# A change to a kernel

A Trainium2 kernel in raw Bass. Each change is traced through the code before it is run; then its result is given, and at the end why.

## The inputs

From the reference program:

~~~python
kernel_name = 'mk_adaln_attn_ffn_d1_seqx_r8_682e4a'
~~~

The reference program's inputs, by name, type and shape:

~~~text
x: float32 [4, 256, 256]
fside_BxSxS_0: float32 [4, 256, 256]
cond_512: float32 [4, 64]
L0_cond_w: float32 [256]
L0_cond_u: float32 [256]
L0_attn_w_qkv: float32 [768, 256]
L0_attn_b_qkv: float32 [768]
L0_attn_w_out: float32 [256, 256]
L0_attn_b_out: float32 [256]
L0_cond2_w: float32 [256]
L0_cond2_u: float32 [256]
L0_ffn_W_up: float32 [1024, 256]
L0_ffn_W_gate: float32 [1024, 256]
L0_ffn_W_down: float32 [256, 1024]
~~~

## The kernel

This version passes the check below. Parts that the changes do not touch are left out, as marked.

~~~python
import math
from contextlib import ExitStack
import concourse.bass as bass
from concourse import mybir
from concourse.alu_op_type import AluOpType as ALU
ACT = mybir.ActivationFunctionType
AX = mybir.AxisListType
F32 = mybir.dt.float32
F16 = mybir.dt.float16
BF16 = mybir.dt.bfloat16
P = 128
B, T, C = 4, 256, 256
TD = 64
H, HD = 16, 16
E = 1024
CT = C // P
QT = T // P
ET = E // P
EG = 2
NG = ET // EG
CW = CT * T
HP = H // 2
NJ = HP // CT
NT = 6
PAIR = 2 * HD
SOFTMAX_SCALE = HD ** -0.5
CLAMP = 30.0
EXP_CLAMP = math.exp(CLAMP)
DEN_MIN = 1e-8
QUANT_EPS = 1e-8
X_SCALE = 16.0
ROUND = 1.5 * 2 ** 23
MASKED = -1e30
STACK = 64
ROW_MAX = STACK - 1
HALF_ONES = 0x3C003C00
V_W, V_U, V_BQ, V_BK, V_BO, V_BV, V_COLS = 0, 4, 8, 10, 12, 14, 16
def build(nc, x_d, k_d, cond_d, vec_d, wqkv_d, wo_d, wup_d, wgate_d, wdown_d, out_d):
    with ExitStack() as ctx:
        def sb(name, shape, dt=F32):
            return ctx.enter_context(nc.sbuf_tensor(name, shape, dt))
        def sem(name):
            return ctx.enter_context(nc.semaphore(name))
        x_t = sb("x_t", [P, B, CT, T])
# ... lines 45 to 50 left out
        w_tern = [sb(f"w_tern{i}", [P, 2048], F16) for i in range(3)]
# ... lines 52 to 93 left out
        out_scale = sb("out_scale", [P, 1])
        gd_scale = sb("gd_scale", [P, 1])
        silu = sb("silu", [P, 2, T])
        hid = sb("hid", [P, 2, EG, T])
        hid_hi = sb("hid_hi", [P, 2, EG, T], F16)
        hid_lo = sb("hid_lo", [P, 2, EG, T], F16)
        wide = [ctx.enter_context(nc.psum_tensor(f"wide{i}", [P, 2, 512], F32)) for i in range(2)]
        attn_ps = ctx.enter_context(nc.psum_tensor("attn_ps", [P, QT, 512], F32))
        acc_ps = ctx.enter_context(nc.psum_tensor("acc_ps", [P, CT, T], F32))
        turn_ps = ctx.enter_context(nc.psum_tensor("turn_ps", [P, CT, T], F32))
# ... lines 104 to 136 left out
        rowlog_done, rowrec_done, heads_t_done, proj_done, x1_done = (
            sem(n) for n in ("rowlog_done", "rowrec_done", "heads_t_done", "proj_done", "x1_done"))
        tanh1_done, x2_done, x2hi_done, x2lo_done = (
            sem(n) for n in ("tanh1_done", "x2_done", "x2hi_done", "x2lo_done"))
        abs_done, abs_total, bo_total, bo_done, scale_done, inv_done, scaled_done, tern_done = (
            sem(n) for n in ("abs_done", "abs_total", "bo_total", "bo_done", "scale_done", "inv_done",
                             "scaled_done", "tern_done"))
        negx_exp, x_log, tanhx_done, silu_done = (
            sem(n) for n in ("negx_exp", "x_log", "tanhx_done", "silu_done"))
        ug_done, hid_done, hidhi_done, hidlo_done, down_done, y_done, y_out_in = (
            sem(n) for n in ("ug_done", "hid_done", "hidhi_done", "hidlo_done",
                             "down_done", "y_done", "y_out_in"))
        last_hi, last_lo = (sem(n) for n in ("last_hi", "last_lo"))
        tail_exp, tail_log = (sem(n) for n in ("tail_exp", "tail_log"))
        def tail_bank(e):
            return wide[e // 2 % 2][:, e % 2, :]
        def tokens_of(tile, h):
            return tile[:, :, h * P:(h + 1) * P]
        def pair(ap):
            return ap.rearrange("p (a b) -> p a b", a=CT)
        SPREAD = ((0, 0), (1, 0), (0, 1))
        def flat(ap):
            return ap.rearrange("p a b -> p (a b)")
        def wait_key_exp(engine, b):
            engine.wait_ge(ek_done if b < 2 else ek_exp, b + 1)
        def by_dma(c, b):
            return b >= 2 if c == 0 else b < B - 1
        def wait_extra_added(engine, c, b):
            if by_dma(c, b):
                engine.wait_ge(extra_in[c], 16 * (b - 1 if c == 0 else b + 1))
            else:
                engine.wait_ge(fwd_extra[c], b + 1 if c == 0 else 1)
        def wait_summed(engine, c, b):
            if by_dma(c, b):
                engine.wait_ge(sum_in[c], 16 * (b - 1 if c == 0 else b + 1))
            else:
                engine.wait_ge(sum_done[c], b + 1 if c == 0 else 1)
        def wait_extra_exp(engine, c, b):
            engine.wait_ge(ex_done[c] if b < 2 - c else ex_exp[c], b + 1)
        block = ctx.enter_context(nc.Block())
        @block.sync
        def _(sp):
            sp.dma_start(k_t[:, 0], k_d[:, 0]).then_inc(k_in0, 16)
            sp.dma_start(x_t[:, 0], x_d[:, 0]).then_inc(x_in0, 16)
            sp.dma_start(wqkv[:, :, :], wqkv_d).then_inc(wqkv_in, 16)
            sp.dma_start(k_t[:, 1:B], k_d[:, 1:B]).then_inc(k_in, 16)
            sp.dma_start(x_t[:, 1:B], x_d[:, 1:B]).then_inc(x_in, 16)
            for i, w_d in enumerate((wup_d, wgate_d, wdown_d)):
                sp.dma_start(w_raw[i][:, :], w_d).then_inc(w_in[i], 16)
            sp.dma_start(wo[:, :, :], wo_d).then_inc(wo_in, 16)
            sp.wait_ge(zeros_q, 2)
            for b in range(B):
                stack = stacks[b % 2]
                sp.wait_ge(stack_ones, b % 2 + 1)
                if b >= 2:
                    sp.wait_ge(score_t_done, NT * (b - 1))
                for side in (1, 0):
                    sp.wait_ge(hi_done[side], b + 1)
                    for r, parts in enumerate(SPREAD):
                        if parts[side] == 0:
                            sp.dma_start(stack[r::4, side, :, :], halves[:, side, 0, :, :]).then_inc(stack_in, 16)
                    sp.wait_ge(lo_done[side], b + 1)
                    for r, parts in enumerate(SPREAD):
                        if parts[side] == 1:
                            sp.dma_start(stack[r::4, side, :, :], halves[:, side, 1, :, :]).then_inc(stack_in, 16)
                sp.wait_ge(neg_done, b + 1)
                sp.dma_start(stack[ROW_MAX::STACK, 0, :, :], neg_max[:, :]).then_inc(max_row_in, 16)
                if b:
                    sp.wait_ge(y_done, b)
                    sp.dma_start(out_d[:, b - 1], x_t[:, b - 1]).then_inc(y_out_in, 16)
            sp.wait_ge(y_done, B)
            sp.dma_start(out_d[:, B - 1], x_t[:, B - 1]).then_inc(y_out_in, 16)
            sp.wait_ge(y_out_in, 16 * B)
        @block.gpsimd
        def _(pool):
            def values_of_keys(b):
                wait_key_exp(pool, b)
                nc.gpsimd.tensor_tensor(ek[b % 3][:, 0, :], ek[b % 3][:, 1, :], flat(k_t[:, b]),
                                        ALU.mult).then_inc(ekv_done, 1)
            def extra_products(c, b):
                wait_extra_exp(pool, c, b)
                nc.gpsimd.tensor_tensor(extra[c][:, 0, :], extra[c][:, 1, :], flat(k_t[:, b]),
                                        ALU.mult).then_inc(prod_done[c], 1)
            def send_extra(c, b):
                pool.wait_ge(prod_done[c], b + 1)
                pool.wait_ge(fwd_done[c], 4 * b + 4)
                pool.dma_start(fwd[c][:, :, :], extra[c][:, :, :], accum_op=ALU.add).then_inc(extra_in[c], 16)
            def send_backward(c, b):
                wait_extra_added(pool, c, b)
                pool.wait_ge(bwd_done[c], 4 * b + 4)
                pool.dma_start(fwd[c][:, :, :], bwd[c][:, :, :], accum_op=ALU.add).then_inc(sum_in[c], 16)
            def bound_keys():
                pool.wait_ge(k_in, 16)
                nc.gpsimd.tensor_scalar(k_top[:, :, :], k_t[:, 2:B].rearrange("p b c t -> p b (c t)"), CLAMP, None,
                                        ALU.min).then_inc(k_top_done, 1)
            def bound_sums(c):
                for ct in range(CT):
                    u = V_U + 2 * c + ct
                    nc.gpsimd.tensor_scalar(uk_top[c][:, :, ct * T:(ct + 1) * T], k_t[:, 2 - c:B, ct, :],
                                            vec[:, u:u + 1], CLAMP, ALU.add, ALU.min).then_inc(uk_top_done[c], 1)
            def low_hidden(b, g):
                pool.wait_ge(hidhi_done, (NG - 1) * b + g + 1)
                if g >= 2:
                    pool.wait_ge(down_done, NG * b + g - 1)
                nc.gpsimd.tensor_tensor(hid_lo[:, g % 2], hid[:, g % 2], hid_hi[:, g % 2],
                                        ALU.subtract).then_inc(hidlo_done, 1)
# ... lines 243 to 297 left out
            def log_and_exp():
                nc.scalar.preload_act_table_set("natural_log_exp_and_others")
            def key_exp(b):
                if b >= 3:
                    act.wait_ge(fwd_done[1], 4 * (b - 2))
                    act.wait_ge(bwd_done[1], 4 * (b - 2))
                if b >= 2:
                    act.wait_ge(k_top_done, 1)
                nc.scalar.activation(ek[b % 3][:, 1, :], flat(k_t[:, b]) if b < 2 else k_top[:, b - 2, :],
                                     ACT.Exp).then_inc(ek_exp, 1)
            def extra_exp(c, b):
                if b:
                    wait_extra_added(act, c, b - 1)
                if b >= 2 - c:
                    act.wait_ge(uk_top_done[c], CT)
                    nc.scalar.activation(extra[c][:, 1, :], uk_top[c][:, b - 2 + c, :], ACT.Exp).then_inc(ex_exp[c], 1)
                    return
                for ct in range(CT):
                    u = V_U + 2 * c + ct
                    ex = nc.scalar.activation(extra[c][:, 1, ct * T:(ct + 1) * T], k_t[:, b, ct, :], ACT.Exp,
                                              bias=vec[:, u:u + 1])
                ex.then_inc(ex_exp[c], 1)
            def first_reciprocal(c, b):
                act.wait_ge(den_done[c], b + 1)
                nc.scalar.activation(rec[c][:, :], fwd[c][:, 1, :], ACT.Ln).then_inc(log_done[c], 1)
                act.wait_ge(log_done[c], b + 1)
                nc.scalar.activation(rec[c][:, :], rec[c][:, :], ACT.Exp, scale=-1.0).then_inc(rec_done[c], 1)
            def sigmoid_x(b):
                nc.scalar.activation(sig_x[:, b, :], flat(x_t[:, b]), ACT.Exp, scale=-1.0).then_inc(negx_exp, 1)
                act.wait_ge(negx_exp, b + 1)
                nc.scalar.activation(sig_x[:, b, :], sig_x[:, b, :], ACT.Ln, bias=1.0).then_inc(x_log, 1)
                act.wait_ge(x_log, b + 1)
                nc.scalar.activation(sig_x[:, b, :], sig_x[:, b, :], ACT.Exp, scale=-1.0).then_inc(sigx_done, 1)
            def sigmoid_x_by_tanh(b):
                nc.scalar.activation(sig_x[:, b, :], flat(x_t[:, b]), ACT.Tanh, scale=0.5).then_inc(tanhx_done, 1)
                act.wait_ge(tanhx_done, b - 1)
                nc.scalar.activation(sig_x[:, b, :], sig_x[:, b, :], ACT.Copy, scale=0.5,
                                     bias=0.5).then_inc(sigx_done, 1)
            def high_halves(b, side):
                bias, bank = ((V_BQ, acc_ps), (V_BK, turn_ps))[side]
                act.wait_ge(qk_done[side], b + 1)
                if b:
                    act.wait_ge(stack_in, 32 * len(SPREAD) * b)
                for ct in range(CT):
                    hi = nc.scalar.activation(halves[:, side, 0, ct, :], bank[:, ct, :], ACT.Identity,
                                              bias=vec[:, bias + ct:bias + ct + 1])
                hi.then_inc(hi_done[side], 1)
            def copy_values(b):
                act.wait_ge(v_proj_done, b + 1)
                if not b:
                    act.wait_ge(v_zeros, 1)
                for kt in range(QT):
                    src = wide[1][:, 0, kt * C:(kt + 1) * C].rearrange("p (h d) -> p h d", h=H)
                    out = v_pad[:, kt, HD:].rearrange("p (h d) -> p h d", h=H)[:, :, 0:HD]
                    copied = nc.scalar.activation(out, src, ACT.Copy)
                copied.then_inc(v_copied, 1)
            def minus_maxima(b):
                act.wait_ge(max_turned, b + 1)
                nc.scalar.activation(neg_max[:, :], turn_ps[0:H, 0, :], ACT.Copy, scale=-1.0).then_inc(neg_done, 1)
            def exp_probs(b, j):
                act.wait_ge(score_t_done, NT * b + j + 1)
                nc.scalar.activation(probs[:, j, :], flat(wide[j % 2][:, :, :]), ACT.Exp,
                                     scale=SOFTMAX_SCALE).then_inc(prob_done, 1)
            def row_reciprocals(b):
                act.wait_ge(av_done, b + 1)
                nc.scalar.activation(row_rec[:, :], attn_ps[:, 1, :], ACT.Ln).then_inc(rowlog_done, 1)
                act.wait_ge(rowlog_done, b + 1)
                nc.scalar.activation(row_rec[:, :], row_rec[:, :], ACT.Exp, scale=-1.0).then_inc(rowrec_done, 1)
            def tail_row_reciprocals(h):
                act.wait_ge(av_done, B + h)
                out = tokens_of(pair(row_rec[:, :]), h)
                nc.scalar.activation(out, pair(attn_ps[:, h, 2 * P:]), ACT.Ln).then_inc(rowlog_done, 1)
                act.wait_ge(rowlog_done, B + h)
                nc.scalar.activation(out, out, ACT.Exp, scale=-1.0).then_inc(rowrec_done, 1)
            def tail_sigmoid():
                out = tokens_of(pair(x2[:, :]), 0)
                act.wait_ge(x1_done, 2 * B)
                nc.scalar.activation(out, tokens_of(x_t[:, B - 1], 0), ACT.Exp, scale=-1.0).then_inc(tail_exp, 1)
                act.wait_ge(tail_exp, 1)
                nc.scalar.activation(out, out, ACT.Ln, bias=1.0).then_inc(tail_log, 1)
                act.wait_ge(tail_log, 1)
                nc.scalar.activation(out, out, ACT.Exp, scale=-1.0).then_inc(tanh1_done, 1)
            def tanh_x1(b):
                for ct in range(CT):
                    act.wait_ge(x1_done, 2 * b + ct + 1)
                    nc.scalar.activation(x2[:, ct * T:(ct + 1) * T], x_t[:, b, ct, :], ACT.Tanh,
                                         scale=0.5).then_inc(tanh1_done, 1)
            def silu_up(b, e):
                act.wait_ge(ug_done, ET * b + e + 1)
                if e >= 2:
                    act.wait_ge(hid_done, ET * b + e - 1)
                up = attn_ps[:, e % 2, 0:T] if b + 1 < B else tail_bank(e)[:, 0:T]
                nc.scalar.activation(silu[:, e % 2], up, ACT.Silu,
                                     scale=up_scale[:, 0:1]).then_inc(silu_done, 1)
            def high_hidden(b, g):
                act.wait_ge(hid_done, ET * b + EG * (g + 1))
                if g >= 2:
                    act.wait_ge(down_done, NG * b + g - 1)
                nc.scalar.activation(hid_hi[:, g % 2], hid[:, g % 2], ACT.Copy).then_inc(hidhi_done, 1)
# ... lines 397 to 427 left out
            def scale_weights(i):
                act.wait_ge(inv_done, 1)
                nc.scalar.activation(w_raw[i][:, :], w_raw[i][:, :], ACT.Copy,
                                     scale=w_inv[:, i:i + 1], bias=ROUND).then_inc(scaled_done, 1)
            def ternary_weights(i, part=slice(0, 2048)):
                act.wait_ge(scaled_done, i + 1)
                act.wait_ge(roundneg_made, 1)
                nc.scalar.activation(w_tern[i][:, part], w_raw[i][:, part], ACT.Sign,
                                     bias=round_neg[:, 0:1]).then_inc(tern_done, 1)
# ... lines 437 to 498 left out
            tail_sigmoid()
            tail_row_reciprocals(1)
            nc.scalar.preload_act_table(ACT.Silu)
            f = B - 1
            for ct in range(CT):
                act.wait_ge(x1_done, 2 * B + ct + 1)
                nc.scalar.activation(x2[:, ct * T + P:(ct + 1) * T], x_t[:, f, ct, P:T], ACT.Tanh,
                                     scale=0.5).then_inc(tanh1_done, 1)
            for e in range(ET):
                silu_up(f, e)
                if e % EG == 0 and e:
                    high_hidden(f, e // EG - 1)
        @block.vector
        def _(dve):
            def clamp_keys(b):
                dve.wait_ge(ek_exp, b + 1)
                nc.vector.tensor_scalar(ek[b % 3][:, 1, :], ek[b % 3][:, 1, :], EXP_CLAMP, None,
                                        ALU.min).then_inc(ek_done, 1)
            def clamp_extra(c, b):
                dve.wait_ge(ex_exp[c], b + 1)
                nc.vector.tensor_scalar(extra[c][:, 1, :], extra[c][:, 1, :], EXP_CLAMP, None,
                                        ALU.min).then_inc(ex_done[c], 1)
            def scan_ready(b, half):
                if half:
                    wait_key_exp(dve, b)
                else:
                    dve.wait_ge(ekv_done, b + 1)
            def forward(c, b, half, tiles=range(CT)):
                if b:
                    dve.wait_ge((wkv1_done, wkv2_done)[c], b)
                scan_ready(b, half)
                for ct in tiles:
                    d = decay[:, 2 * c + ct, b, :].broadcast_to([P, T])
                    nc.vector.tensor_tensor_scan(fwd[c][:, half, ct * T:(ct + 1) * T], d,
                                                 ek[b % 3][:, half, ct * T:(ct + 1) * T], 0.0,
                                                 ALU.mult, ALU.add).then_inc(fwd_done[c], 1)
            def backward(c, b, half, tiles=range(CT)):
                if b:
                    wait_summed(dve, c, b - 1)
                scan_ready(b, half)
                for ct in tiles:
                    d = decay[:, 2 * c + ct, b, :].broadcast_to([P, T - 1])
                    lo, hi = ct * T, (ct + 1) * T
                    after, at = slice(hi - 1, lo, -1), slice(hi - 2, lo - 1 if lo else None, -1)
                    nc.vector.tensor_tensor_scan(bwd[c][:, half, at], ek[b % 3][:, half, after], d, 0.0,
                                                 ALU.add, ALU.mult).then_inc(bwd_done[c], 1)
            def add_extra(c, b):
                dve.wait_ge(prod_done[c], b + 1)
                dve.wait_ge(fwd_done[c], 4 * b + 4)
                nc.vector.tensor_tensor(fwd[c][:, :, :], fwd[c][:, :, :], extra[c][:, :, :],
                                        ALU.add).then_inc(fwd_extra[c], 1)
            def sums(c, b):
                wait_extra_added(dve, c, b)
                dve.wait_ge(bwd_done[c], 4 * b + 4)
                nc.vector.tensor_tensor(fwd[c][:, :, :], fwd[c][:, :, :], bwd[c][:, :, :],
                                        ALU.add).then_inc(sum_done[c], 1)
            def bound_denominator(c, b):
                wait_summed(dve, c, b)
                nc.vector.tensor_scalar(fwd[c][:, 1, :], fwd[c][:, 1, :], DEN_MIN, None,
                                        ALU.max).then_inc(den_done[c], 1)
            def refine(c, b):
                first_product(c, b)
                second_product(c, b)
            def first_product(c, b):
                dve.wait_ge(rec_done[c], b + 1)
                nc.vector.tensor_tensor(err[c][:, :], fwd[c][:, 1, :], rec[c][:, :],
                                        ALU.mult).then_inc(err_done[c], 1)
            def second_product(c, b):
                dve.wait_ge(err_done[c], b + 1)
                nc.vector.scalar_tensor_tensor(err[c][:, :], err[c][:, :], 2.0, rec[c][:, :],
                                               ALU.subtract, ALU.mult).then_inc(recn_done[c], 1)
            def gate_first(b):
                dve.wait_ge(sigx_done, b + 1)
                wait_summed(dve, 0, b)
                nc.vector.tensor_tensor(fwd[0][:, 0, :], fwd[0][:, 0, :], sig_x[:, b],
                                        ALU.mult).then_inc(numsig_done, 1)
            def first_wkv(b):
                dve.wait_ge(recn_done[0], b + 1)
                dve.wait_ge(numsig_done, b + 1)
                if b:
                    dve.wait_ge(v_proj_done, b)
                nc.vector.scalar_tensor_tensor(flat(wkv1[:, :, :]), fwd[0][:, 0, :], gain[:, 0, b, :], err[0][:, :],
                                               ALU.mult, ALU.mult).then_inc(wkv1_done, 1)
            def second_wkv(b):
                dve.wait_ge(recn_done[1], b + 1)
                nc.vector.scalar_tensor_tensor(wkv2[:, b, :], fwd[1][:, 0, :], gain[:, 1, b, :], err[1][:, :],
                                               ALU.mult, ALU.mult).then_inc(wkv2_done, 1)
            def low_halves(b, side):
                bias, bank = ((V_BQ, acc_ps), (V_BK, turn_ps))[side]
                dve.wait_ge(hi_done[side], b + 1)
                if b:
                    dve.wait_ge(stack_in, 32 * len(SPREAD) * b)
                for ct in range(CT):
                    lo = nc.vector.scalar_tensor_tensor(
                        halves[:, side, 1, ct, :], bank[:, ct, :], vec[:, bias + ct:bias + ct + 1],
                        halves[:, side, 0, ct, :], ALU.add, ALU.subtract)
                lo.then_inc(lo_done[side], 1)
            def maxima(b, j):
                if j == 0 and b:
                    dve.wait_ge(max_turned, b)
                dve.wait_ge(score_done, NT * b + j + 1)
                if j < 2:
                    qt, pair0, per = 0, 4 * j, 4
                else:
                    qt, pair0, per = 1, 2 * (j - 2), 2
                out = row_max[:, qt, :].rearrange("p (a q) -> p a q", a=2)[:, :, pair0:pair0 + per]
                src = wide[j % 2][:, :, :].rearrange("p a (q k) -> p a q k", q=per)
                nc.vector.tensor_reduce(out, src, AX.X, ALU.max).then_inc(max_done, 1)
            def normalize(b):
                dve.wait_ge(rowrec_done, b + 1)
                nc.vector.tensor_tensor(flat(heads_t[:, :, :]), attn_ps[:, 0, :], row_rec[:, :],
                                        ALU.mult).then_inc(heads_t_done, 1)
            def residual(b):
                dve.wait_ge(proj_done, b + 1)
                for ct in range(CT):
                    nc.vector.scalar_tensor_tensor(x_t[:, b, ct, :], attn_ps[:, 1, ct * T:(ct + 1) * T],
                                                   bo_v[:, ct:ct + 1], x_t[:, b, ct, :],
                                                   ALU.add, ALU.add).then_inc(x1_done, 1)
            def ffn_input(b):
                dve.wait_ge(wkv2_done, b + 1)
                for ct in range(CT):
                    part = slice(ct * T, (ct + 1) * T)
                    dve.wait_ge(tanh1_done, 2 * b + ct + 1)
                    nc.vector.scalar_tensor_tensor(x2_hi[:, ct, :], x2[:, part], 1.0, wkv2[:, b, part],
                                                   ALU.add, ALU.mult).then_inc(x2hi_done, 1)
                dve.wait_ge(x2hi_done, 2 * b + 2)
                nc.vector.scalar_tensor_tensor(x2[:, :], x2[:, :], 1.0, wkv2[:, b, :],
                                               ALU.add, ALU.mult).then_inc(x2_done, 1)
                dve.wait_ge(x2_done, b + 1)
                nc.vector.tensor_tensor(flat(x2_lo[:, :, :]), x2[:, :], flat(x2_hi[:, :, :]),
                                        ALU.subtract).then_inc(x2lo_done, 1)
            def tail_normalize(h):
                dve.wait_ge(rowrec_done, B + h)
                nc.vector.tensor_tensor(tokens_of(heads_t, h), pair(attn_ps[:, h, 0:2 * P]),
                                        tokens_of(pair(row_rec[:, :]), h), ALU.mult).then_inc(heads_t_done, 1)
            def tail_residual(h):
                dve.wait_ge(proj_done, B + h)
                part = slice(h * P, (h + 1) * P)
                for ct in range(CT):
                    nc.vector.scalar_tensor_tensor(x_t[:, B - 1, ct, part], turn_ps[:, ct, part],
                                                   bo_v[:, ct:ct + 1], x_t[:, B - 1, ct, part],
                                                   ALU.add, ALU.add).then_inc(x1_done, 1)
            def tail_input(h):
                f = B - 1
# ... lines 643 to 645 left out
                if h == 0:
                    dve.wait_ge(tanh1_done, 2 * f + 1)
                    nc.vector.scalar_tensor_tensor(tokens_of(x2_hi, h), x, scalar, w, op,
                                                   ALU.mult).then_inc(x2hi_done, 1)
                else:
                    for ct in range(CT):
                        dve.wait_ge(tanh1_done, 2 * f + 2 + ct)
                        nc.vector.scalar_tensor_tensor(x2_hi[:, ct, P:T], x[:, ct, :], scalar, w[:, ct, :], op,
                                                       ALU.mult).then_inc(x2hi_done, 1)
                dve.wait_ge(x2hi_done, 2 * f + 1 + 2 * h)
                nc.vector.scalar_tensor_tensor(x, x, scalar, w, op, ALU.mult).then_inc(x2_done, 1)
                dve.wait_ge(x2_done, B + h)
                nc.vector.tensor_tensor(tokens_of(x2_lo, h), x, tokens_of(x2_hi, h),
                                        ALU.subtract).then_inc(x2lo_done, 1)
            def gate(b, e):
                dve.wait_ge(silu_done, ET * b + e + 1)
                g = e // EG
                if g >= 2 and e % EG == 0:
                    dve.wait_ge(hidlo_done, (NG - 1) * b + g - 1)
                gated = attn_ps[:, e % 2, T:2 * T] if b + 1 < B else tail_bank(e)[:, T:2 * T]
                nc.vector.tensor_tensor(hid[:, g % 2, e % EG], silu[:, e % 2], gated,
                                        ALU.mult).then_inc(hid_done, 1)
            def last_halves(b):
                dve.wait_ge(hid_done, ET * (b + 1))
                dve.wait_ge(down_done, NG * b + 2)
                nc.vector.tensor_copy(hid_hi[:, 1], hid[:, 1]).then_inc(last_hi, 1)
                dve.wait_ge(last_hi, b + 1)
                nc.vector.tensor_tensor(hid_lo[:, 1], hid[:, 1], hid_hi[:, 1], ALU.subtract).then_inc(last_lo, 1)
            def tail_halves(e):
                f, i = B - 1, e % EG
                dve.wait_ge(hid_done, ET * f + e + 1)
                dve.wait_ge(down_done, NG * f + 2)
                nc.vector.tensor_copy(hid_hi[:, 1, i], hid[:, 1, i]).then_inc(last_hi, 1)
                dve.wait_ge(last_hi, B + i)
                nc.vector.tensor_tensor(hid_lo[:, 1, i], hid[:, 1, i], hid_hi[:, 1, i],
                                        ALU.subtract).then_inc(last_lo, 1)
            def tail_low(g):
                f = B - 1
                dve.wait_ge(hidhi_done, (NG - 1) * f + g + 1)
                if g >= 2:
                    dve.wait_ge(down_done, NG * f + g - 1)
                nc.vector.tensor_tensor(hid_lo[:, g % 2], hid[:, g % 2], hid_hi[:, g % 2],
                                        ALU.subtract).then_inc(hidlo_done, 1)
            def finish(b):
                dve.wait_ge(down_done, NG * (b + 1))
                nc.vector.scalar_tensor_tensor(flat(x_t[:, b]), flat(acc_ps[:, :, :]), out_scale[:, 0:1],
                                               flat(x_t[:, b]), ALU.mult, ALU.add).then_inc(y_done, 1)
            def first_gate(b):
                for half in (1, 0):
# ... lines 695 to 700 left out
                    nc.vector.tensor_tensor(fwd[0][:, half, :], fwd[0][:, half, :], extra[0][:, half, :],
                                            ALU.add).then_inc(with_extra, 1)
                    dve.wait_ge(with_extra, b + 1)
                    dve.wait_ge(bwd_done[0], 4 * b + (2 if half else 4))
                    nc.vector.tensor_tensor(fwd[0][:, half, :], fwd[0][:, half, :], bwd[0][:, half, :],
                                            ALU.add).then_inc(summed, 1)
                    dve.wait_ge(summed, b + 1)
                    if half:
# ... lines 709 to 714 left out
            dve.wait_ge(ek_done, 1)
            nc.vector.tensor_tensor(ek[0][:, 0, :], ek[0][:, 1, :], flat(k_t[:, 0]), ALU.mult).then_inc(ekv_done, 1)
            clamp_extra(0, 0)
            dve.wait_ge(cond_in, 16)
            nc.vector.tensor_reduce(tsum[:, :], cond_b[:, :, :], AX.X, ALU.add).then_inc(tsum_done, 1)
            dve.wait_ge(ex_done[0], 1)
            nc.vector.tensor_tensor(extra[0][:, 0, :], extra[0][:, 1, :], flat(k_t[:, 0]),
                                    ALU.mult).then_inc(prod_done[0], 1)
            dve.wait_ge(expt_done, 1)
            nc.vector.tensor_scalar(exp_t[:, :], exp_t[:, :], 1.0, None, ALU.add).then_inc(tfsum_done, 1)
            dve.wait_ge(tfsum_done, 1)
            nc.vector.reciprocal(tf[:, :], exp_t[:, :]).then_inc(tf_done, 1)
            dve.wait_ge(tf_done, 1)
            nc.vector.tensor_scalar(half_tf[:, :], tf[:, :], 0.5, 0.5, ALU.mult, ALU.add).then_inc(half_done, 1)
            nc.vector.tensor_scalar(gain[:, 0, :, 0], tf[:, :], -0.2, -0.8, ALU.mult, ALU.add).then_inc(gain_done, 1)
            dve.wait_ge(half_done, 1)
            dve.wait_ge(decayw_done, 1)
            for i in range(2):
                nc.vector.tensor_scalar(decay[:, i, :, 0], half_tf[:, :], decay_w[:, i:i + 1], None,
                                        ALU.mult).then_inc(decay_done, 1)
            dve.wait_ge(decay_done, 2)
            dve.wait_ge(gain_done, 1)
            dve.wait_ge(tails_zero, 2)
            first_gate(0)
            nc.vector.tensor_scalar(gain[:, 1, :, 0], tf[:, :], -0.1 * X_SCALE, -0.4 * X_SCALE,
                                    ALU.mult, ALU.add).then_inc(gain_done, 1)
            for i in range(2, 4):
                nc.vector.tensor_scalar(decay[:, i, :, 0], half_tf[:, :], decay_w[:, i:i + 1], None,
                                        ALU.mult).then_inc(decay_done, 1)
            dve.wait_ge(decay_done, 4)
            dve.wait_ge(gain_done, 2)
# ... lines 746 to 753 left out
                forward(1, 0, half)
            for b in range(B):
                more, f = b + 1 < B, b - 1
                if b:
                    if b > 1:
                        normalize(f)
                        second_wkv(f)
                        if more:
                            backward(0, b + 1, 0)
                        else:
                            backward(1, b, 0)
                    residual(f)
                    ffn_input(f)
                    maxima(b, 0)
                    gate(f, 0)
                    maxima(b, 1)
                    gate(f, 1)
                    maxima(b, 2)
                    gate(f, 2)
                    maxima(b, 3)
                    gate(f, 3)
                    maxima(b, 4)
                    gate(f, 4)
                    maxima(b, 5)
                    gate(f, 5)
                    forward(1, b, 1)
                    gate(f, 6)
# ... lines 781 to 808 left out
                else:
                    dve.wait_ge(abs_total, 1)
                    nc.vector.tensor_scalar(w_scale[:, :], acc_ps[:, 0, 0:3], 1.0 / (C * E), QUANT_EPS,
                                            ALU.mult, ALU.add).then_inc(scale_done, 1)
                    dve.wait_ge(scale_done, 1)
                    nc.vector.reciprocal(w_inv[:, :], w_scale[:, :]).then_inc(inv_done, 1)
                    nc.vector.tensor_scalar(up_scale[:, :], w_scale[:, 0:1], 1.0 / X_SCALE, None,
                                            ALU.mult).then_inc(scale_done, 1)
                    nc.vector.tensor_tensor(gd_scale[:, :], w_scale[:, 1:2], w_scale[:, 2:3],
                                            ALU.mult).then_inc(scale_done, 1)
                    dve.wait_ge(scale_done, 3)
                    nc.vector.tensor_scalar(out_scale[:, :], gd_scale[:, :], 1.0 / X_SCALE, None,
                                            ALU.mult).then_inc(scale_done, 1)
                    for j in range(NT):
                        maxima(0, j)
                    first_gate(1)
                    dve.wait_ge(bo_total, 1)
                    nc.vector.tensor_tensor(bo_v[:, :], acc_ps[:, 1, 0:2], vec[:, V_BO:V_BO + 2],
                                            ALU.add).then_inc(bo_done, 1)
                    bound_denominator(1, 0)
                    dve.wait_ge(scale_done, 4)
                    dve.wait_ge(bo_done, 1)
                    for half in (1, 0):
                        forward(0, 2, half)
                    for half in (1, 0):
                        backward(0, 2, half)
                    first_product(1, 0)
                    normalize(0)
                    second_product(1, 0)
                    low_halves(1, 1)
                    second_wkv(0)
                    low_halves(1, 0)
            f = B - 1
            first_product(1, f)
            tail_residual(0)
            second_product(1, f)
            second_wkv(f)
            tail_input(0)
            tail_normalize(1)
            tail_residual(1)
            tail_input(1)
            for e in range(ET):
                g = e // EG
                gate(f, e)
                if e % EG == 0 and g:
                    tail_low(g - 1)
                if g == NG - 1:
                    tail_halves(e)
            finish(f)
        @block.tensor
        def _(pe):
            def queries_or_keys(b, side):
                bank = (acc_ps, turn_ps)[side]
                if side == 1:
                    pe.wait_ge(wkv1_done, b + 1)
                if side == 0 and b > 1:
                    pe.wait_ge(y_done, b - 1)
                if side == 0 and b == 1:
                    pe.wait_ge(bo_done, 1)
                if side == 1 and b:
                    pe.wait_ge(neg_done, b)
                for et in range(CT):
                    for dt in range(CT):
                        at = side * C + et * P
                        mm = nc.tensor.matmul(bank[:, et, :], wqkv[:, dt, at:at + P],
                                              wkv1[:, dt, :], start=(et == 0 and dt == 0),
                                              stop=(dt == CT - 1), skip_group_check=True)
                mm.then_inc(qk_done[side], 1)
            def values(b):
                if b:
                    pe.wait_ge(prob_done, NT * b)
                for kt in range(QT):
                    for dt in range(CT):
                        mm = nc.tensor.matmul(wide[1][:, 0, kt * C:(kt + 1) * C], wkv1[:, dt, kt * P:(kt + 1) * P],
                                              wqkv[:, dt, 2 * C:3 * C], start=(kt == 0 and dt == 0),
                                              stop=(dt == CT - 1), skip_group_check=True)
                mm.then_inc(v_proj_done, 1)
            def keep_busy(n, bank):
                for _ in range(n):
                    nc.tensor.matmul(bank, identity_b[:, :],
                                     mask_kq[:, :].unsqueeze(1).broadcast_to([P, 4, P]), start=True, stop=True)
            def up_gate(b, e, part=None):
                if e >= 2:
                    pe.wait_ge(hid_done, ET * b + e - 1)
                if b == 0 and e == 0:
                    pe.wait_ge(tern_done, 2)
# ... lines 895 to 908 left out
                if part != 0:
                    mm.then_inc(ug_done, 1)
            def down(b, g):
                parts = ((hid_hi, hidhi_done), (hid_lo, hidlo_done))
                if g == 0:
                    if b + 1 < B:
                        pe.wait_ge(lo_done[0], b + 2)
                    else:
                        pe.wait_ge(y_done, b)
                if b == 0 and g % 2 == 0:
                    pe.wait_ge(tern_done, 3 + g // 2)
                for half, done in parts:
                    if g == NG - 1:
                        pe.wait_ge(last_hi if half is hid_hi else last_lo, b + 1)
                    else:
                        pe.wait_ge(done, (NG - 1) * b + g + 1)
                    for e in range(EG):
                        if g == NG - 1 and b == B - 1:
                            pe.wait_ge(last_hi if half is hid_hi else last_lo, B + e)
                        for dt in range(CT):
                            at = (EG * g + e) * C + dt * P
                            first = g == 0 and e == 0 and dt == 0 and half is hid_hi
                            mm = nc.tensor.matmul(acc_ps[:, dt, :], w_tern[2][:, at:at + P],
                                                  half[:, g % 2, e, :], start=first,
                                                  stop=(g == NG - 1 and e == EG - 1 and half is hid_lo),
                                                  skip_group_check=True)
                mm.then_inc(down_done, 1)
            def rows(b, side, a, pair, n, lo, hi):
                return stacks[b % 2][STACK * a:STACK * a + n, side, pair, lo:hi]
            def scores(b, j):
                if j == 0:
                    pe.wait_ge(stack_in, 32 * len(SPREAD) * (b + 1))
                if j == 1:
                    pe.wait_ge(v_copied, b + 1)
                if j >= 2:
                    pe.wait_ge(max_done, NT * b + j - 1)
                pair0, per, width = (4 * j, 4, P) if j < 2 else (2 * (j - 2), 2, T)
                q0 = 0 if j < 2 else P
                tile = wide[j % 2][:, :, :].rearrange("p a (q k) -> p a q k", q=per)
                for a in range(2):
                    nc.tensor.matmul(tile[:, a, :, width - P:width], identity_b[:, :],
                                     mask_qk[:, :].unsqueeze(1).broadcast_to([P, per, P]),
                                     start=True, stop=False, skip_group_check=True)
                for i in range(per):
                    for a in range(2):
                        mm = nc.tensor.matmul(tile[:, a, i, :], rows(b, 0, a, pair0 + i, ROW_MAX, q0, q0 + P),
                                              rows(b, 1, a, pair0 + i, ROW_MAX, 0, width),
                                              start=False, stop=True, skip_group_check=True)
                mm.then_inc(score_done, 1)
            def turn_maxima(b):
                pe.wait_ge(max_done, NT * b + NT)
                for qt in range(QT):
                    mm = nc.tensor.transpose(turn_ps[0:H, 0, qt * P:(qt + 1) * P], row_max[:, qt, :],
                                             identity[:, :])
                mm.then_inc(max_turned, 1)
            def score_t(b, j):
                pair0, per, k0, width = (2 * j, 2, 0, T) if j < 4 else (4 * (j - 4), 4, P, P)
# ... lines 966 to 981 left out
            def weigh(b, j):
                if j == 0:
                    pe.wait_ge(v_copied, b + 1)
                    if b:
                        pe.wait_ge(hid_done, ET * b)
                pe.wait_ge(prob_done, NT * b + j + 1)
                per, kt, q0 = (2, 0, 0) if j < 4 else (4, 1, P)
                prob = probs[:, j, :].rearrange("p (a s q) -> p a s q", a=2, s=per)
                for first in range(0, 2 * per, 4):
                    for what in range(2):
                        for i in range(first, first + 4):
                            h = (4 * j if j < 4 else 8 * (j - 4)) + i
                            lo, ct, second = 32 * (i % 4), h // 8, h // 4 % 2
                            at = PAIR * h + HD * (1 - second)
                            left = (v_pad[:, kt, at:at + PAIR] if what == 0
                                    else ones_pad[:, HD * (1 - second):HD * (1 - second) + PAIR])
                            mm = nc.tensor.matmul(attn_ps[lo:lo + 32, what, ct * T + q0:(ct + 1) * T], left,
                                                  prob[:, i % 2, i // 2, :], start=(j == 0),
                                                  stop=(second == 1 and (j >= 4 or q0 == 0)),
                                                  skip_group_check=True)
                if j == NT - 1:
                    mm.then_inc(av_done, 1)
# ... lines 1004 to 1043 left out
            def tail_project(h):
                pe.wait_ge(heads_t_done, B + h)
                part = slice(h * P, (h + 1) * P)
                for et in range(CT):
                    for dt in range(CT):
                        mm = nc.tensor.matmul(turn_ps[:, et, part], wo[:, dt, et * P:(et + 1) * P],
                                              heads_t[:, dt, part], start=(et == 0 and dt == 0),
                                              stop=(dt == CT - 1), skip_group_check=True)
                mm.then_inc(proj_done, 1)
            def tail_up_gate(e, halves, part=None):
                f = B - 1
                if e >= 4 and 0 in halves:
                    pe.wait_ge(hid_done, ET * f + e - 3)
                if e == 0 and 0 in halves:
                    pe.wait_ge(prob_done, NT * B)
                lo, hi = P * halves[0], P * (halves[-1] + 1)
                for x, half in enumerate((x2_hi, x2_lo)):
                    if part not in (None, x):
                        continue
                    if e == 0 and x == 1:
                        pe.wait_ge(x2lo_done, B + halves[-1])
                    for dt in range(CT):
                        if e == 0 and x == 0:
                            pe.wait_ge(x2hi_done, 2 * f + 1 + (1 + dt if halves[-1] else 0))
                        for w in range(2):
                            at = dt * E + e * P
                            mm = nc.tensor.matmul(tail_bank(e)[:, w * T + lo:w * T + hi],
                                                  w_tern[w][:, at:at + P], half[:, dt, lo:hi],
                                                  start=(0 in halves and w == 0 and dt == 0 and x == 0),
                                                  stop=(dt == CT - 1 and x == 1), skip_group_check=True)
                if part != 0 and 1 in halves:
                    mm.then_inc(ug_done, 1)
            def project(b):
                pe.wait_ge(heads_t_done, b + 1)
                for et in range(CT):
                    for dt in range(CT):
                        mm = nc.tensor.matmul(attn_ps[:, 1, et * T:(et + 1) * T], wo[:, dt, et * P:(et + 1) * P], heads_t[:, dt, :],
                                              start=(et == 0 and dt == 0), stop=(dt == CT - 1),
                                              skip_group_check=True)
                mm.then_inc(proj_done, 1)
# ... lines 1084 to 1097 left out
            for b in range(B):
# ... lines 1099 to 1127 left out
                else:
# ... lines 1129 to 1140 left out
                    for et in range(CT):
                        for dt in range(CT):
                            mm = nc.tensor.matmul(acc_ps[:, 1, et:et + 1], wo[:, dt, et * P:(et + 1) * P],
                                                  vec[:, V_BV + dt:V_BV + dt + 1], start=(dt == 0),
                                                  stop=(dt == CT - 1), skip_group_check=True)
                    mm.then_inc(bo_total, 1)
                    keep_busy(5, attn_ps[:, 1, :])
                    for j in range(NT):
# ... lines 1149 to 1170 left out
                score_t(b, 2)
                weigh(b, 0)
                score_t(b, 3)
                weigh(b, 1)
                score_t(b, 4)
                weigh(b, 2)
                queries_or_keys(b + 1, 1)
                score_t(b, 5)
                weigh(b, 3)
                queries_or_keys(b + 1, 0)
                weigh(b, 4)
                weigh(b, 5)
            tail_up_gate(0, (0,))
            tail_up_gate(1, (0,))
            tail_project(1)
            tail_up_gate(2, (0,))
            for part in range(2):
                for e in range(3):
                    tail_up_gate(e, (1,), part)
            f = B - 1
            for e in range(3, ET):
                tail_up_gate(e, (0, 1))
                if e in (5, 7):
                    down(f, e // EG - 2)
            down(f, NG - 2)
            down(f, NG - 1)
def kernel(x, fside_BxSxS_0, cond_512, L0_cond_w, L0_cond_u, L0_attn_w_qkv, L0_attn_b_qkv, L0_attn_w_out,
           L0_attn_b_out, L0_cond2_w, L0_cond2_u, L0_ffn_W_up, L0_ffn_W_gate, L0_ffn_W_down):
    import numpy as np
    import concourse.bacc as bacc
    from concourse.bass_utils import run_bass_kernel_spmd
    def tiles_first(a):
        a = np.asarray(a)
        return np.ascontiguousarray(a.reshape(a.shape[0] // P, P, -1).transpose(1, 0, 2))
    def tokens(a):
        return np.ascontiguousarray(np.asarray(a).reshape(B, T, CT, P).transpose(3, 0, 2, 1))
    ct, a, i, j = np.meshgrid(np.arange(CT), np.arange(2), np.arange(HD), np.arange(NJ), indexing="ij")
# ... lines 1208 to 1225 left out
    aps = [nc.dram_tensor(n, a.shape, mybir.dt.from_np(a.dtype), kind="ExternalInput").ap()
           for n, a in arrays.items()]
    out = nc.dram_tensor("out_d", (P, B, CT, T), F32, kind="ExternalOutput").ap()
# ... lines 1229 to 1233 left out
~~~

## The check

Each version is built for the chip and then run in the instruction-level simulator with its race detector on. The run must end, and the outputs must be finite and agree with the reference within bounds. A version can fail by a data race, a semaphore race, a deadlock, NaN or inf, wrong values, a read of memory that it has not written, or a refusal by the build. The simulator fills memory that was never written with NaN and refuses most reads of bytes that still belong to an earlier tile.

## Change 1, to the kernel above

~~~diff
--- before.py
+++ after.py
@@ -146,7 +146,7 @@
         ug_done, hid_done, hidhi_done, hidlo_done, down_done, y_done, y_out_in = (
             sem(n) for n in ("ug_done", "hid_done", "hidhi_done", "hidlo_done",
                              "down_done", "y_done", "y_out_in"))
-        last_hi, last_lo = (sem(n) for n in ("last_hi", "last_lo"))
+        last_hi, last_lo, last_down = (sem(n) for n in ("last_hi", "last_lo", "last_down"))
         tail_exp, tail_log = (sem(n) for n in ("tail_exp", "tail_log"))
         def tail_bank(e):
             return wide[e // 2 % 2][:, e % 2, :]
@@ -204,9 +204,10 @@
                 if b:
                     sp.wait_ge(y_done, b)
                     sp.dma_start(out_d[:, b - 1], x_t[:, b - 1]).then_inc(y_out_in, 16)
-            sp.wait_ge(y_done, B)
-            sp.dma_start(out_d[:, B - 1], x_t[:, B - 1]).then_inc(y_out_in, 16)
-            sp.wait_ge(y_out_in, 16 * B)
+            for ct in range(CT):
+                sp.wait_ge(y_done, B + ct)
+                sp.dma_start(out_d[:, B - 1, ct], x_t[:, B - 1, ct]).then_inc(y_out_in, 16)
+            sp.wait_ge(y_out_in, 16 * (B + 1))
         @block.gpsimd
         def _(pool):
             def values_of_keys(b):
@@ -508,6 +509,10 @@
                 silu_up(f, e)
                 if e % EG == 0 and e:
                     high_hidden(f, e // EG - 1)
+            for i in range(EG):
+                act.wait_ge(hid_done, ET * B - EG + i + 1)
+                act.wait_ge(down_done, NG * f + 2)
+                nc.scalar.activation(hid_hi[:, 1, i], hid[:, 1, i], ACT.Copy).then_inc(last_hi, 1)
         @block.vector
         def _(dve):
             def clamp_keys(b):
@@ -671,11 +676,8 @@
                 nc.vector.tensor_copy(hid_hi[:, 1], hid[:, 1]).then_inc(last_hi, 1)
                 dve.wait_ge(last_hi, b + 1)
                 nc.vector.tensor_tensor(hid_lo[:, 1], hid[:, 1], hid_hi[:, 1], ALU.subtract).then_inc(last_lo, 1)
-            def tail_halves(e):
+            def tail_low_half(e):
                 f, i = B - 1, e % EG
-                dve.wait_ge(hid_done, ET * f + e + 1)
-                dve.wait_ge(down_done, NG * f + 2)
-                nc.vector.tensor_copy(hid_hi[:, 1, i], hid[:, 1, i]).then_inc(last_hi, 1)
                 dve.wait_ge(last_hi, B + i)
                 nc.vector.tensor_tensor(hid_lo[:, 1, i], hid[:, 1, i], hid_hi[:, 1, i],
                                         ALU.subtract).then_inc(last_lo, 1)
@@ -763,8 +765,14 @@
                         else:
                             backward(1, b, 0)
                     residual(f)
+                    if b == 1:
+                        second_wkv(f)
                     ffn_input(f)
+                    if b == 1:
+                        backward(0, 2, 0, (0,))
                     maxima(b, 0)
+                    if b == 1:
+                        backward(0, 2, 0, (1,))
                     gate(f, 0)
                     maxima(b, 1)
                     gate(f, 1)
@@ -830,13 +838,11 @@
                     dve.wait_ge(bo_done, 1)
                     for half in (1, 0):
                         forward(0, 2, half)
-                    for half in (1, 0):
-                        backward(0, 2, half)
+                    backward(0, 2, 1)
+                    normalize(0)
                     first_product(1, 0)
-                    normalize(0)
+                    low_halves(1, 1)
                     second_product(1, 0)
-                    low_halves(1, 1)
-                    second_wkv(0)
                     low_halves(1, 0)
             f = B - 1
             first_product(1, f)
@@ -852,9 +858,12 @@
                 gate(f, e)
                 if e % EG == 0 and g:
                     tail_low(g - 1)
-                if g == NG - 1:
-                    tail_halves(e)
-            finish(f)
+            tail_low_half(ET - 2)
+            tail_low_half(ET - 1)
+            for ct in range(CT):
+                dve.wait_ge(last_down, ct + 1)
+                nc.vector.scalar_tensor_tensor(x_t[:, f, ct], acc_ps[:, ct, :], out_scale[:, 0:1], x_t[:, f, ct],
+                                               ALU.mult, ALU.add).then_inc(y_done, 1)
         @block.tensor
         def _(pe):
             def queries_or_keys(b, side):
@@ -932,7 +941,10 @@
                                                   half[:, g % 2, e, :], start=first,
                                                   stop=(g == NG - 1 and e == EG - 1 and half is hid_lo),
                                                   skip_group_check=True)
-                mm.then_inc(down_done, 1)
+                            if b == B - 1 and g == NG - 1 and e == EG - 1 and half is hid_lo:
+                                mm.then_inc(last_down, 1)
+                if not (b == B - 1 and g == NG - 1):
+                    mm.then_inc(down_done, 1)
             def rows(b, side, a, pair, n, lo, hi):
                 return stacks[b % 2][STACK * a:STACK * a + n, side, pair, lo:hi]
             def scores(b, j):
@@ -1180,15 +1192,20 @@
                 queries_or_keys(b + 1, 0)
                 weigh(b, 4)
                 weigh(b, 5)
-            tail_up_gate(0, (0,))
-            tail_up_gate(1, (0,))
+            for part in range(2):
+                for e in range(2):
+                    tail_up_gate(e, (0,), part)
             tail_project(1)
             tail_up_gate(2, (0,))
-            for part in range(2):
-                for e in range(3):
-                    tail_up_gate(e, (1,), part)
+            tail_up_gate(3, (0,))
+            for e in range(3):
+                tail_up_gate(e, (1,), 0)
+            tail_up_gate(0, (1,), 1)
+            tail_up_gate(3, (1,), 0)
+            for e in range(1, 4):
+                tail_up_gate(e, (1,), 1)
             f = B - 1
-            for e in range(3, ET):
+            for e in range(4, ET):
                 tail_up_gate(e, (0, 1))
                 if e in (5, 7):
                     down(f, e // EG - 2)
~~~

### Trace

1. Hunks in order.
 - New semaphore `last_down`.
 - SP: the final store is split by ct and waits `y_done` at `B + ct`; the end wait becomes `16 * (B + 1)`.
 - ACT: two Copy activations write `hid_hi[:, 1, i]` and increment `last_hi`.
 - DVE: `tail_halves` becomes `tail_low_half`, without the copy and two waits.
 - DVE, b == 1: `second_wkv(0)` moves after `residual(0)`; `backward(0, 2, 0)` is split around `maxima(1, 0)`.
 - DVE, b == 0: only `backward(0, 2, 1)` stays; normalize, products and low_halves are reordered.
 - DVE tail: `finish(f)` becomes two half updates from `acc_ps[:, ct, :]`, gated by `last_down`.
 - PE `down`: the last two matmuls increment `last_down`; the last `down_done` increment goes.
 - PE tail: `tail_up_gate` calls are reordered, and e = 3 is split by halves.

2. SP counts. B = 4. The loop stores batches 0, 1, 2, giving `y_out_in` 48. The two tail stores add 32, so 80 = 16 * 5. `y_done` reaches 3 from the earlier finishes, then 4 and 5. `out_d[:, B - 1, ct]` and `x_t[:, B - 1, ct]` are both [128, 256]. The counts and shapes agree.

3. ACT copies. Can `hid_hi[:, 1, i]` be overwritten while group 1 is still read? The lines are `act.wait_ge(hid_done, ET * B - EG + i + 1)`, values 31 and 32, and `act.wait_ge(down_done, NG * f + 2)`, value 14. Value 14 means `down(f, 1)` has completed, and that waited for `hidlo_done` 11, so `tail_low(1)` has read the slot too. `hid[:, 1, i]` comes from gates 6 and 7, which raise hid_done to 31 and 32. Both operands are in SBUF and the output is fp16, legal for ScalarE.

4. Which increments meet `last_hi`? DVE supplies 1, 2, 3 from `last_halves`; ACT supplies 4 and 5. ACT's first copy follows hid_done 31, which DVE issues after its own `dve.wait_ge(last_hi, b + 1)` for b = 2. So 3 is reached before ACT adds. PE waits for 4, then for `B + e` = 4 and 5. One sequence of increments meets each wait.

5. `tail_low_half` waits only for last_hi 4 and 5. Its write to `hid_lo[:, 1, i]` needs `down(f, 1)` finished, and ACT's down_done 14 precedes last_hi 4. Its read of `hid[:, 1, 1]` follows gate 7 through ACT's wait for 32. The dropped waits are carried by ACT.

6. Is there a cycle at the end? `silu_up(f, 7)` precedes the copies on ACT, and needs ug_done 32. PE runs `tail_up_gate(7, (0, 1))`, which waits `hid_done` 24 + 4 = 28, then `down(f, 1)`, `down(f, 2)`, `down(f, 3)`. `down(f, 2)` needs hidhi_done and hidlo_done at 12, from `high_hidden(f, 2)` and `tail_low(2)`; both come after hid_done 30 and down_done 13. Nothing there needs the copies, so they run and release `down(f, 3)`. Every printed down_done wait in the tail is at most 14, while the count now ends at 15; the only printed wait for 16 was in the removed `finish(f)` call.

7. `second_wkv(0)` later. It reads `fwd[1][:, 0, :]` and `err[1]`. The next writer `forward(1, 1, 1)` comes after `gate(f, 5)` and waits wkv2_done 1, already issued. `ffn_input(0)` waits wkv2_done 1 and directly follows the moved call. `recn_done[1]` comes from `second_product(1, 0)` in the b = 0 pass. Order holds on one queue, with waits.

8. `backward(0, 2, 0)` split. Half 1 gives bwd_done[0] 9 and 10; tiles 0 and 1 of half 0 give 11 and 12. Each call repeats the waits for `sum_done[0]` 2 and `ekv_done` 3, both previously met at an earlier point. ek[2] serves batch 2 only, since batch 3 uses ek[0]. `send_backward(0, 2)` wants 12 and gets it later. Pool's call order is left out; the printed DVE calls from the old place of `backward(0, 2, 0)` through `maxima(1, 0)` show no wait on a pool increment other than ekv_done.

9. The b = 0 reorder. `normalize(0)` waits rowrec_done 1, `first_product(1, 0)` waits rec_done, `second_product(1, 0)` waits err_done, and `low_halves(1, 1)` waits hi_done[1] 2. None uses another's output except the two products, which keep their order.

10. PE tail. Bank e = 3 is `wide[1][:, 1, :]`. Its old scores data is covered by `pe.wait_ge(prob_done, NT * B)`, value 24, in the e = 0 call. Its `start` falls on half 0, w = 0, dt = 0, x = 0, once; later pieces land with bits clear and then accumulate. x2lo_done is waited at 4 in part 1 of e = 0, and at 5 in the second pass. ug_done rises in the order e = 0, 1, 2, 3, matching 25 to 28. `tail_up_gate(4, (0, 1))` waits hid_done 25, whose producer needs only ug_done 25.

11. The final reads. PE's last trips in `down(f, 3)` are e = 1, half is hid_lo, dt = 0 then dt = 1. dt = 0 writes `acc_ps[:, 0, :]` and raises last_down to 1; dt = 1 writes `acc_ps[:, 1, :]` and raises it to 2. As stated in the Trainium skill's TensorE page, matmuls complete in order, so value 1 truly means column tile 0 is complete. Byte overlap does not occur.

12. Do the two tiles share a bank? `acc_ps` is [P, CT, T] fp32: 2 * 256 * 4 = 2048 bytes per partition. The PSUM tensors use 4 + 2 + 1 + 1 = 8 banks, so both column tiles lie in one bank. DVE's `dve.wait_ge(last_down, ct + 1)` at ct = 0 passes at value 1, and `scalar_tensor_tensor` then reads `acc_ps[:, 0, :]` on all 128 partitions. Nothing makes PE's dt = 1 matmul finish before that read: PE needs no further wait, and DVE waits for 2 only after issuing the first half. The two accesses are unordered on the same bank and all four quadrants.

13. Does disjointness of columns save it? The Trainium skill's PSUM page says a TensorE write against a VectorE read in one bank and quadrant raises a collision even on disjoint columns, and that guarding goes by bank and quadrant. The removed `finish` waited for the whole `down`, which ordered this pair. The new split removes that.

14. Weighing. Counts, slots and waits of the other hunks close. The one fault followed through is the read of `acc_ps[:, 0, :]` beside the matmul into `acc_ps[:, 1, :]`. It rests on the race check judging PSUM by bank; the byte ranges alone would be clean. The forecast is a PSUM bank conflict between VectorE and TensorE at the tail.

Verdict before the run: it fails with a data race (chance of passing: 22 in 100).

### Result

The version failed with a data race.

~~~text
PsumBankConflict: PSUM bank conflict (core 0): DVE READ(acc_ps) and the earlier PE WRITE(acc_ps) both use PSUM bank 6, partitions 0-31, and nothing orders them: the earlier instruction is PE instruction #1182 and engine DVE is only synchronized with PE instructions through #1181.
Prior Instruction I-2544 :  PE Matmult out=[dt.float32@acc_ps_set+256:[[512, 128], [1, 256]]] in=[dt.float16@hid_lo_set+768:[[1024, 128], [1, 256]], dt.float16@w_tern2_set+1920:[[2048, 128], [1, 128]]] start_tensor_calc=False stop_tensor_calc=True tile_size=(128, 128) tile_position=(0, 0)  update:S[last_down]++1
Current Instruction I-1167 : DVE TensorScalarPtr wait:S[last_down]>=1 out=[dt.float32@x_t_set+1536:[[2048, 128], [1, 256]]] in=[dt.float32@acc_ps_set:[[512, 128], [1, 256]], dt.float32@out_scale_set:[[1, 128], [1, 1]], dt.float32@x_t_set+1536:[[2048, 128], [1, 256]]] op0=AluOpType.mult reverse0=False op1=AluOpType.add reverse1=False apply_transpose=False is_tensor_scalar_addr=False is_scalar_tensor_tensor=True is_tensor_tensor_scan=False negate_second_output=False  update:S[y_done]++1
~~~

## Trying a fix

Step 12 found this fault: PE instruction #1182, the dt = 1 matmul, writes `acc_ps` from +256 in bank 6, while DVE's `last_down` >= 1 orders it only through #1181. The first DVE read must wait for `CT` increments.

~~~diff
--- before.py
+++ after.py
@@ -862,5 +862,5 @@
             tail_low_half(ET - 1)
             for ct in range(CT):
-                dve.wait_ge(last_down, ct + 1)
+                dve.wait_ge(last_down, CT)
                 nc.vector.scalar_tensor_tensor(x_t[:, f, ct], acc_ps[:, ct, :], out_scale[:, 0:1], x_t[:, f, ct],
                                                ALU.mult, ALU.add).then_inc(y_done, 1)
~~~

PE raises `last_down` twice, so `CT` = 2 is reachable and orders both `acc_ps` reads after the last write into bank 6. PE waits for nothing from these updates, so no cycle arises. The split updates and stores stay: `y_done` still ends at 5 and `y_out_in` at 80. The failure came at the first tail update, so little printed work could still hide a second fault; a wrong value or a fault in the stores remains possible. Chance of passing: 94 in 100.

The patched version passed the check.

The patched version passed, which confirms that waiting for `CT` increments orders both `acc_ps` reads after the last matmul; it was not run on a chip. The patch cures the fault. It gives up the overlap of the first tail update with the dt = 1 matmul, while the two updates and the two stores stay split. No other printed place needs the same mend. The other hunks were tested only together.

## Why change 1 failed

The Trainium skill's PSUM page decides the case: accesses of two engines are guarded by bank and quadrant, not by address. In the kernel before the change, `finish(f)` waited for `down_done` 16, raised by the last matmul, before it read any of `acc_ps`. A chip is harmed whenever the two accesses overlap in time; this kernel was not run there.

The trace in hindsight. The forecast was right. Steps 11 to 13 decided it, and the message confirms the pair and the bank.

Step 7 is false in "The next writer `forward(1, 1, 1)`": that call writes `fwd[1][:, 1, :]`, while `second_wkv(0)` reads `fwd[1][:, 0, :]`; the call for half 0 is not printed.

Step 8 left Pool's order open and wrote "previously met at an earlier point" without showing it. The patched version keeps those DVE moves and passes, which settles them for the simulator, along with the semaphore counts and the PE tail order.

To carry over. When a wait on a whole matmul group is split so that a reader starts after part of it, compute whether the part read and the part still being written share a PSUM bank and quadrant; disjoint columns do not separate them.
